# A change to a kernel

A Trainium2 kernel in raw Bass. Each change is traced through the code before it is run; then its result is given, and at the end why.

## The kernel

This version passes the check below. Parts that the changes do not touch are left out, as marked.

~~~python
import math
from contextlib import ExitStack
import concourse.bass as bass
from concourse import mybir
from concourse.alu_op_type import AluOpType as ALU
F32 = mybir.dt.float32
U32 = mybir.dt.uint32
I32 = mybir.dt.int32
ACT = mybir.ActivationFunctionType
AX = mybir.AxisListType.X
P = 128
LN_EPS = 1e-5
TOP_K = 8
# ... lines 14 to 25 left out
ORDER_C = [
    (1, "post", "va3", "dve"), (1, "own", "v10", "act"), (1, "own", "v11", "dve"),
# ... lines 28 to 80 left out
        for _, kind, x, of in self.order:
# ... lines 82 to 85 left out
    def out(self, j, name):
        if isinstance(j, int) and j < 0:
            return 0
        kind = next(k for _, k, x, _ in self.order if x == name)
        return self.before(j + {"pre": -1, "post": 1, "own": 0}[kind], name) + 1
    def run(self, hooks, i, h, par, first=False, last=False):
        for slot, kind, name, _ in self.order:
# ... lines 93 to 100 left out
def walk(eng, n_seq, body):
    body(0, 0, True, False)
    body(1, 1, False, False)
    with eng.Fori(1, n_seq // 2 - 1) as pair:
# ... lines 105 to 108 left out
def bcast(v, n, p=P):
    return v.rearrange("(o n) -> o n", o=1).to_broadcast([p, n])
# ... lines 111 to 114 left out
def experts_shape(t):
    NB, NQ, _ = t["x"].shape
    E = t["L1_ffn_W_up"].shape[0]
    cap = -(-NB * NQ // P) * P + P
    tiles = (TOP_K * NB * NQ + (P - 1) * E) // P
# ... lines 120 to 123 left out
    NB, NQ, D = t["x"].shape
    H = 16
# ... lines 126 to 142 left out
        chosen=sb("chosen", [NQ, E]),
# ... lines 144 to 149 left out
    NB, NQ, D = t["x"].shape
# ... lines 151 to 164 left out
        NB, NQ, D = t["x"].shape
# ... lines 166 to 170 left out
def load_sequence(sp, t, to, j, par, x_free=None, ctx_free=None):
# ... lines 172 to 182 left out
def setup(nc, t, w, bank, first):
    NB, NQ, D = t["x"].shape
    H, CC = 16, D // P
    DK0 = D // H
    E = t["L1_ffn_W_up"].shape[0]
    with ExitStack() as es:
# ... lines 189 to 193 left out
        CAP, _ = experts_shape(t)
# ... lines 195 to 329 left out
def layer0_phase(nc, t, w, bank, arriving, x1pre_d, ctxT_d, rows_d):
    x, ctx = t["x"], t["ctx_512"]
    NB, NQ, D = x.shape
    NK = ctx.shape[1]
    H, CC = 16, D // P
# ... lines 335 to 340 left out
    uses = Lanes(ORDER_A, NB)
# ... lines 342 to 368 left out
    with ExitStack() as es:
# ... lines 370 to 379 left out
        xln, x1ln = sb("xln", [NQ, D]), sb("x1ln", [NQ, D])
# ... lines 381 to 383 left out
        CAP, _ = experts_shape(t)
# ... lines 385 to 399 left out
        lane_full, lane_free = ({lane: sem(f"{lane}_lane_{a}") for lane in lane_bank} for a in ("full", "free"))
        x_stats, x_rstd, x_normed, xres_ready = sem("x_stats"), sem("x_rstd"), sem("x_normed"), sem("xres_ready")
        y_stats, y_rstd, y_normed = sem("y_stats"), sem("y_rstd"), sem("y_normed")
        spare_set, updated, padded, cf_made = sem("spare_set"), sem("updated"), sem("padded"), sem("cf_made")
        def wait_kept(eng, i, n):
            by_dve, by_act = kept(i, n)
            wait(eng, kept_dve, by_dve)
            wait(eng, kept_act, by_act)
        def freed(eng, j, name):
            wait(eng, lane_free[uses.lane[name]], uses.out(j, name))
        with nc.Block() as block:
            @block.sync
            def _(sp):
                def load(j, par):
                    def x_free():
                        wait(sp, x_normed, j - 1)
                        wait(sp, xres_ready, j - 1)
                    load_sequence(sp, t, arriving, j, par, x_free, lambda: freed(sp, j - 2, "ctxT"))
                def store(p):
                    freed(sp, p, "h_in")
                    sp.dma_start(seq(x1pre_d, p), stage[:]).then_inc(stored, 16)
# ... lines 421 to 434 left out
                def body(i, par, first, last):
                    if not (isinstance(i, int) and i + 2 >= NB):
                        load(i + 2, par)
                    if not last:
                        pass_on(i + 1)
                    if not first:
                        store(i - 1)
# ... lines 442 to 446 left out
                store(NB - 1)
# ... lines 448 to 452 left out
            def _(pe):
# ... lines 454 to 473 left out
                def left(mm, name):
                    mm.then_inc(lane_full[uses.lane[name]], 1)
# ... lines 476 to 557 left out
                hooks = {"xT": transposed("xT", xln, x_normed), "ctxT": ctx_transposed, "wo": wo, "lnT": transposed("lnT", x1ln, y_normed),
# ... lines 559 to 596 left out
                mm.then_inc(lane_full["act"], 1)
            def full(eng, lane, n):
                eng.wait_ge(lane_full[lane], n + 1)
                return lane_bank[lane]
            def room_in_pT(eng, i, n):
                wait(eng, lane_full["dve"], uses.out(i - 1, f"va{n // 8}"))
            @block.scalar
            def _(act):
# ... lines 605 to 612 left out
                def keep_turned(i, n):
                    act.wait_ge(turned, H * i + n + 1)
                    room_in_pT(act, i, n)
                    nc.scalar.copy(pT[:, n % PT_RING, :], pt_bank[n % 2][:, :KC * NQ]).then_inc(kept_act, 1)
                def keep_lnT(p, par, n):
                    misc = full(act, "act", n)
                    nc.scalar.copy(flat(x1T[:]), misc[:, :CC * NQ]).then_inc(lane_free["act"], 1)
# ... lines 620 to 625 left out
                def inverse(v):
                    def f(p, par, n):
                        misc = full(act, "act", n)
                        freed(act, p - 1, f"va{v}")
                        nc.scalar.copy(rT[:, v, :], misc[:, :NQ]).then_inc(lane_free["act"], 1)
# ... lines 631 to 640 left out
                def h_into(p, par, n):
                    misc = full(act, "act", n)
                    wait(act, stored, 16 * p)
                    nc.scalar.copy(stage[:, D:2 * D], misc[:NQ, :D]).then_inc(lane_free["act"], 1)
# ... lines 645 to 672 left out
            def _(dve):
# ... lines 674 to 681 left out
                def inverse(i, par, v):
# ... lines 683 to 687 left out
                    nc.vector.tensor_copy(rexp[:, v, :].rearrange("q (h d) -> q h d", d=DK),
                                          rinv[:, heads].unsqueeze(2).to_broadcast([NQ, H // NV, DK])).then_inc(expanded, 1)
# ... lines 690 to 695 left out
                def moments(src, st, j, counted):
                    nc.vector.bn_stats(st[:, 0:6], src).then_inc(counted, 1)
                    wait_apart(dve, counted, 3 * j + 1, spare)
                    nc.vector.bn_aggr(st[:, 6:8], st[:, 0:6]).then_inc(counted, 1)
                    dve.wait_ge(counted, 3 * j + 2)
                    nc.vector.tensor_scalar(st[:, 8:9], st[:, 7:8], LN_EPS, None, ALU.add).then_inc(counted, 1)
# ... lines 702 to 712 left out
                def norm_y(p):
                    norm(stage[:, 0:D], x1ln, stats[:, 1, :], p, y_rstd, y_normed)
# ... lines 715 to 721 left out
                def keep_v(cs):
                    def f(j, par, n):
# ... lines 724 to 726 left out
                        wait(dve, lane_full["dve"], uses.out(j - 2, "va1"))
# ... lines 728 to 742 left out
                def keep_q(j, par, n):
# ... lines 744 to 746 left out
                    for e in range(2):
                        ins = nc.vector.scalar_tensor_tensor(out=qT[par][:, :, e, :], in0=both, scalar=w["half"][:, e:e + 1],
                                                             in1=w["bq0h"][:, e, :].unsqueeze(2).to_broadcast([P, CC, NQ]),
# ... lines 750 to 820 left out
            def _(pool):
                def power(st, j, counted, rstd):
                    pool.wait_ge(counted, 3 * j + 3)
# ... lines 824 to 835 left out
                nc.gpsimd.memset(nowhere[:, D:D + 1], float(NB * NQ * TOP_K)).then_inc(nowhere_made, 1)
# ... lines 837 to 852 left out
def layer1_phase(nc, t, w, bank, x1pre_d, ctxT_d, rows_d, x3_d, wdn, wup, table_d, table, beyond, all_landed, in_wq):
    x, ctx = t["x"], t["ctx_512"]
    NB, NQ, D = x.shape
    NK = ctx.shape[1]
    H, CC = 16, D // P
# ... lines 858 to 865 left out
    uses = Lanes(ORDER_C, NB)
# ... lines 867 to 873 left out
    N_PLACED = 5 + TOP_K
# ... lines 875 to 882 left out
    for one, other in ([("xT", "q0"), ("xT", "q1"), ("va3", "wo"), ("wo", "lnT"), ("lnT", "router"), ("lnT", "shared_up"),
# ... lines 884 to 889 left out
    with ExitStack() as es:
# ... lines 891 to 906 left out
        x1ln = sb("x1ln", [NQ, D])
        xT, x1T = sb("xT", [P, CC, NQ]), sb("x1T", [P, CC, NQ])
        stage, x3 = sb("stage", [NQ, D]), sb("x3", [NQ, D])
# ... lines 910 to 916 left out
        placing, w8 = sb("placing", [NQ, 2 + TOP_K, E]), sb("w8", [NQ, 2 * TOP_K])
        slot_w = sb("slot_w", [NQ, TOP_K])
        ids = es.enter_context(nc.sbuf_tensor("ids", [NQ, TOP_K], U32))
        numbers = es.enter_context(nc.sbuf_tensor("numbers", [NQ, TOP_K], I32))
        rows = sb("rows", [NQ, TOP_K, D + 2])
        rows_last = flat(pT[:])[:NQ, :TOP_K * (D + 2)].rearrange("q (k d) -> q k d", k=TOP_K)
        ids_last, slot_w_last = in_wq([NQ, TOP_K]).bitcast(U32), in_wq([NQ, TOP_K])
        CAP, N = experts_shape(t)
        CH = -(-N // P)
# ... lines 926 to 931 left out
        overlaps = flat(pT[:])[:, TOP_K * (D + 2):TOP_K * (D + 2) + CH * P]
        counted, made, tau_made, spread = sem("counted"), sem("made"), sem("tau_made"), sem("spread")
# ... lines 934 to 939 left out
        lane_full, lane_free = ({lane: sem(f"{lane}_lane_{a}") for lane in lane_bank} for a in ("full", "free"))
        x_stats, x_rstd, x_normed, xres_ready = sem("x_stats"), sem("x_rstd"), sem("x_normed"), sem("xres_ready")
        y_stats, y_rstd, y_normed = sem("y_stats"), sem("y_rstd"), sem("y_normed")
        spare_set, prob_padded = sem("spare_set"), sem("prob_padded")
        h_in_ready, h_ready, x2_ready = sem("h_in_ready"), sem("h_ready"), sem("x2_ready")
        routed, sig_exp, kept_rows = sem("routed"), sem("sig_exp"), sem("kept_rows")
        placed, scattered, shared, shared_exp = sem("placed"), sem("scattered"), sem("shared"), sem("shared_exp")
        wdn_in, numbered, renumbered, weighted = sem("wdn_in"), sem("numbered"), sem("renumbered"), sem("weighted")
        def wait_kept(eng, i, n):
            by_dve, by_act = kept(i, n)
            wait(eng, kept_dve, by_dve)
            wait(eng, kept_act, by_act)
        def freed(eng, j, name):
            wait(eng, lane_free[uses.lane[name]], uses.out(j, name))
        def all_freed(eng, j, *names):
            for of in lane_bank:
                mine = [name for name in names if uses.lane[name] == of]
                if mine:
                    freed(eng, j, later(*mine))
        with nc.Block(no_gpsimd_drain=True) as block:
            @block.sync
            def _(sp):
                def load(j, par):
                    wait(sp, x_normed, j - 1)
                    wait(sp, xres_ready, j - 1)
                    sp.dma_start(xt[par][:], seq(x1pre_d, j)).then_inc(x_in[par], 16)
                    all_freed(sp, j - 2, *(f"k{p}" for p in range(PAIRS)), *(f"v0{c}" for c in range(KC)))
                    all_freed(sp, j - 2, *(f"v1{c}" for c in range(KC)))
                    sp.dma_start(ctxT[par][:], ctxT_d[bass.ds(j, 1)].rearrange("o p k -> (o p) k")).then_inc(ctx_in[par], 16)
                def store(p):
                    freed(sp, p, "shared_down")
                    sp.dma_start(seq(x3_d, p), x3[:]).then_inc(x3_out, 16)
                load(0, 0)
                load(1, 1)
                for e in range(0, E, 8):
                    sp.dma_start(wdn[:, e:e + 8, :], t["L1_ffn_W_down"][e:e + 8].rearrange("e p d -> p e d")).then_inc(wdn_in, 16)
                def body(i, par, first, last):
                    if not (isinstance(i, int) and i + 2 >= NB):
                        load(i + 2, par)
                    if not first and not last:
                        store(i - 1)
                for i in range(NB):
                    body(i, i % 2, i == 0, i == NB - 1)
                def experts_up(group):
                    e = 16 * group
                    for c in range(CC):
                        sp.dma_start(wup[:, e:e + 16, c * P:(c + 1) * P],
# ... lines 987 to 995 stand in the diff
                experts_up(3)
                sp.wait_ge(made, N_TABLE)
                sp.dma_start(table_d.rearrange("(c p) k -> p c k", p=P), tab).then_inc(tab_out, 16)
                sp.wait_ge(tab_out, 16)
                sp.dma_start(table, table_d.rearrange("(o n) k -> o (n k)", o=1)).then_inc(tab_in, 16)
                store(NB - 1)
                sp.wait_ge(wdn_in, 16 * (E // 8))
                sp.wait_ge(x3_out, 16 * NB)
                sp.wait_ge(wup_in, 16 * (E // 16) * CC)
                sp.wait_ge(tab_in, 16)
            @block.tensor
            def _(pe):
                def scores(i, par, g):
                    wait(pe, exped, H * i + 4 * g)
                    all_freed(pe, i, f"q{g // 2}", f"k{2 * g}", f"k{2 * g + 1}")
                    for r in range(4):
                        rows_of = slice(DK * (r % 2), DK * (r % 2) + DK)
                        p = 2 * g + r // 2
                        pe.matmul(s_bank[r][:NQ, :NK], qT[par][rows_of, p, :], kT[par][rows_of, p, :],
                                  start=True, stop=True).then_inc(scored, 1)
                def turn(i, n):
                    wait_kept(pe, i, n - 1)
                    pe.wait_ge(exped, H * i + n + 1)
                    for c in range(KC):
                        mm = pe.transpose(pt_bank[n % 2][:, c * NQ:(c + 1) * NQ],
                                          prob[:, n % RING, c * P:(c + 1) * P], ident[:NQ, :NQ])
                    mm.then_inc(turned, 1)
                def lane(name, n):
                    wait(pe, lane_free[uses.lane[name]], n)
                    return lane_bank[uses.lane[name]]
                def other_lane(name, j, before):
                    if uses.lane[before] != uses.lane[name]:
                        freed(pe, j, before)
                def left(mm, name):
                    mm.then_inc(lane_full[uses.lane[name]], 1)
# ... lines 1031 to 1114 left out
                hooks = {"xT": transposed("xT", xln, x_normed), "wo": wo, "lnT": transposed("lnT", x1ln, y_normed),
# ... lines 1116 to 1122 left out
                pe.wait_ge(prob_padded, 1)
                scores(0, 0, 0)
                def next_scores(i, par, g, last):
                    if g + 1 < NT:
                        scores(i, par, g + 1)
                    elif not last:
                        scores(i + 1, 1 - par, 0)
                def body(i, par, first, last):
                    for g in range(NT):
                        n = 4 * g
                        uses.run(hooks, i, n, par, first, last)
                        next_scores(i, par, g, last)
                        uses.run(hooks, i, n + 1, par, first, last)
                        turn(i, n)
                        turn(i, n + 1)
                        uses.run(hooks, i, n + 2, par, first, last)
                        turn(i, n + 2)
                        turn(i, n + 3)
                        uses.run(hooks, i, n + 3, par, first, last)
                for i in range(NB):
                    body(i, i % 2, i == 0, i == NB - 1)
                def count():
                    pe.wait_ge(exped, H * NB)
                    pe.matmul(bank[0][:, :E], w["ones"][:NQ, :], w["chosen"][:], start=True, stop=False)
                    pe.matmul(bank[0][:, :E], w["ones"][:NQ, :], rt[:, 4, :], start=False, stop=True).then_inc(counted, 1)
                rank_alone = hooks["rank"]
                def rank_and_count(p, par, n):
                    rank_alone(p, par, n)
                    count()
                hooks["rank"] = rank_and_count
                uses.run(hooks, NB, None, 0, last=True)
                for c in range(CH):
                    pe.wait_ge(made, N_MADE - CH + c + 1)
# ... lines 1156 to 1162 stand in the diff
                return lane_bank[lane]
            def valued(eng, i, g):
                wait(eng, lane_full["dve"], uses.out(i, f"va{g}"))
            def room_in_pT(eng, i, n):
                g = n // 4 - PT_RING // 4
                valued(eng, i if g >= 0 else i - 1, g % NT)
            def room_in_vals(eng, j, half):
                valued(eng, j - 1, 2 * half + 1)
            @block.scalar
            def _(act):
                def exponentials(i, par, n):
                    r = n % 4
                    act.wait_ge(maxed, H * i + n + 1)
                    if n == 0:
                        wait(act, inverted, NT * (i - 1))
                    wait(act, turned, H * i + n + 1 - RING)
                    nc.scalar.activation(prob[:, n % RING, :NK], s_bank[r][:NQ, :NK], ACT.Exp, bias=nmax[:, r:r + 1],
                                         accum_out=rsum[:, par, n:n + 1]).then_inc(exped, 1)
                def keep_turned(i, n):
                    act.wait_ge(turned, H * i + n + 1)
                    room_in_pT(act, i, n)
                    nc.scalar.copy(pT[:, n % PT_RING, :], pt_bank[n % 2][:, :KC * NQ]).then_inc(kept_act, 1)
                def q(g):
                    def f(j, par, n):
                        misc = full(act, "act", n)
                        wait(act, scored, H * (j - 1))
                        nc.scalar.activation(flat(qT[par][:, 4 * g:4 * g + 4, :]), misc[:, :4 * NQ], ACT.Copy,
                                             scale=float(DK) ** -0.5).then_inc(lane_free["act"], 1)
                    return f
                def k(p):
                    def f(j, par, n):
                        misc = full(act, "act", n)
                        wait(act, scored, H * (j - 1))
                        nc.scalar.copy(kT[par][:, p, :], misc[:, :NK]).then_inc(lane_free["act"], 1)
                    return f
                def v(half, c):
                    def f(j, par, n):
                        misc = full(act, "act", n)
                        room_in_vals(act, j, half)
                        nc.scalar.copy(vals[:KEYS[c][1], c, half * HALF:(half + 1) * HALF], misc[:KEYS[c][1], :HALF]).then_inc(lane_free["act"], 1)
                    return f
                def inverse(g):
                    def f(p, par, n):
                        misc = full(act, "act", n)
                        freed(act, p if g >= 2 else p - 1, f"va{(g - 2) % NT}")
                        nc.scalar.copy(rT[:, g % 2, :], misc[:, :2 * NQ]).then_inc(lane_free["act"], 1)
# ... lines 1209 to 1216 left out
                def shared_exps(p, par, n):
                    misc = full(act, "act", n)
                    wait(act, shared, 3 * p)
                    nc.scalar.copy(z[:], misc[:, :NQ]).then_inc(lane_free["act"], 1)
                    act.wait_ge(lane_free["act"], n + 1)
                    nc.scalar.activation(sig[:, 0, :], z[:], ACT.Exp, scale=-1.0).then_inc(shared_exp, 1)
                hooks = {f"q{g}": q(g) for g in range(2)} | {f"k{p}": k(p) for p in range(PAIRS) if uses.lane[f"k{p}"] == "act"}
                hooks |= {f"v{half}{c}": v(half, c) for half in range(2) for c in range(KC) if uses.lane[f"v{half}{c}"] == "act"} | {f"r{g}": inverse(g) for g in range(NT)}
                hooks |= {"router": lambda p, par, n: sigmoid_exp(p), "shared_up": shared_exps}
                tanh_h(0)
                uses.run(hooks, -1, None, 1, first=True)
                for n in range(4):
                    exponentials(0, 0, n)
                def next_exponentials(i, par, n, last):
                    if n + 4 < H:
                        exponentials(i, par, n + 4)
                    elif not last:
                        exponentials(i + 1, 1 - par, n + 4 - H)
                def tanhs(i, n, last):
                    if n == 0 and not last:
                        tanh_h(i + 1)
                def body(i, par, first, last):
                    for g in range(NT):
                        n = 4 * g
                        tanhs(i, n, last)
                        uses.run(hooks, i, n, par, first, last)
                        next_exponentials(i, par, n, last)
                        tanhs(i, n + 1, last)
                        uses.run(hooks, i, n + 1, par, first, last)
                        keep_turned(i, n)
                        keep_turned(i, n + 1)
                        next_exponentials(i, par, n + 1, last)
                        tanhs(i, n + 2, last)
                        uses.run(hooks, i, n + 2, par, first, last)
                        next_exponentials(i, par, n + 2, last)
                        next_exponentials(i, par, n + 3, last)
                        tanhs(i, n + 3, last)
                        uses.run(hooks, i, n + 3, par, first, last)
                        keep_turned(i, n + 2)
# ... lines 1256 to 1261 stand in the diff
                def maximum(i, n):
                    r = n % 4
                    dve.wait_ge(scored, H * i + n + 1)
                    nc.vector.tensor_reduce(nmax[:, r:r + 1], s_bank[r][:NQ, :NK], AX, ALU.max, negate=True).then_inc(maxed, 1)
                def keep_turned(i, n):
                    dve.wait_ge(turned, H * i + n + 1)
                    room_in_pT(dve, i, n)
                    nc.vector.tensor_copy(pT[:, n % PT_RING, :], pt_bank[n % 2][:, :KC * NQ]).then_inc(kept_dve, 1)
                def inverse(i, par, g):
                    heads = slice(4 * g, 4 * g + 4)
                    dve.wait_ge(exped, H * i + 4 * g + 4)
                    nc.vector.reciprocal(rinv[:, heads], rsum[:, par, heads]).then_inc(inverted, 1)
                    dve.wait_ge(inverted, NT * i + g + 1)
                    freed(dve, i if g >= 2 else i - 1, f"r{(g - 2) % NT}")
                    nc.vector.tensor_copy(rexp[:, g % 2, :].rearrange("q (h d) -> q h d", d=DK),
                                          rinv[:, heads].unsqueeze(2).to_broadcast([NQ, 4, DK])).then_inc(expanded, 1)
                def normalise(g):
                    def f(i, par, n):
                        misc = full(dve, "dve", n)
                        freed(dve, i, f"r{g}")
                        nc.vector.tensor_tensor(flat(oT[par][:, 2 * g:2 * g + 2, :]), misc[:, :2 * NQ], rT[:, g % 2, :],
                                                ALU.mult).then_inc(lane_free["dve"], 1)
                    return f
                def moments(src, st, j, counted):
                    nc.vector.bn_stats(st[:, 0:6], src).then_inc(counted, 1)
                    wait_apart(dve, counted, 3 * j + 1, spare)
                    nc.vector.bn_aggr(st[:, 6:8], st[:, 0:6]).then_inc(counted, 1)
                    dve.wait_ge(counted, 3 * j + 2)
                    nc.vector.tensor_scalar(st[:, 8:9], st[:, 7:8], LN_EPS, None, ALU.add).then_inc(counted, 1)
                def norm(src, dst, st, j, rstd, done):
                    dve.wait_ge(rstd, j + 1)
                    nc.vector.tensor_scalar(dst[:], src, st[:, 6:7], st[:, 9:10], ALU.subtract, ALU.mult).then_inc(done, 1)
                def h_sum(j, par):
# ... lines 1295 to 1309 left out
                def norm_y(p):
                    wait(dve, kept_rows, p)
                    norm(stage[:], x1ln, stats[:, 1, :], p, y_rstd, y_normed)
# ... lines 1313 to 1353 left out
                def choose(p):
                    step = counter(routed, N_ROUTER, p, 2)
                    step(nc.vector.max(rts[:, 0:TOP_K], rt[:, 2, :]))
                    step(nc.vector.match_replace(rt[:, 3, :], rts[:, 0:TOP_K], rt[:, 2, :], GONE))
# ... lines 1358 to 1370 left out
                def place_in(p, par, n):
# ... lines 1372 to 1376 left out
                    step(nc.vector.max(w8[:, 0:TOP_K], placing[:, 1, :]), False)
                def pick(p, ks):
                    for k in ks:
                        nc.vector.scalar_tensor_tensor(out=placing[:, 2 + k, :], in0=placing[:, 1, :], scalar=w8[:, k:k + 1], in1=rt[:, 6, :],
                                                       op0=ALU.is_equal, op1=ALU.mult,
                                                       accum_out=w8[:, TOP_K + k:TOP_K + k + 1]).then_inc(placed, 1)
                def place_end(p):
                    nc.vector.tensor_tensor(w["chosen"][:], w["chosen"][:], rt[:, 4, :], ALU.add).then_inc(placed, 1)
                    if p < NB - 1:
                        wait(dve, scattered, 16 * TOP_K * p)
                    nc.vector.tensor_scalar(ids[:] if p < NB - 1 else ids_last, w8[:, 0:TOP_K], -1.0, None, ALU.add).then_inc(placed, 1)
                    dve.wait_ge(placed, N_PLACED * p + N_PLACED - 1)
                    nc.vector.tensor_scalar(slot_w[:] if p < NB - 1 else slot_w_last, w8[:, TOP_K:], g_tanh[:NQ, 3:4], None, ALU.mult).then_inc(placed, 1)
# ... lines 1390 to 1397 left out
                def keep_x3(p, par, n):
                    misc = full(dve, "dve", n)
                    wait(dve, x3_out, 16 * p)
                    nc.vector.scalar_tensor_tensor(out=x3[:], in0=misc[:NQ, :D], scalar=g_tanh[:NQ, 3:4],
# ... lines 1402 to 1408 left out
                parts_y = [(2, moments_y), (4, norm_y), (9, choose), (11, sigmoids), (12, weigh), (9, shared_silu),
                           (15, lambda p: pick(p, range(0, 2))), (14, lambda p: pick(p, range(2, 6))),
                           (13, lambda p: pick(p, range(6, 8))), (15, place_end)]
# ... lines 1412 to 1463 left out
                def tile_counts():
                    dve.wait_ge(counted, 1)
                    dve.wait_ge(tau_made, 1)
                    step(nc.vector.memset(final[:, E:], float(E * CAP)))
                    step(nc.vector.tensor_copy(tau, tau_i))
                    step(nc.vector.tensor_scalar(tiles_i[:, 0, :], bank[0][:, :E], float(P - 1), None, ALU.add))
                    step(nc.vector.tensor_scalar(final[:, :E], bank[0][:, :E], -float(P), 0.0, ALU.add, ALU.max))
                    step(nc.vector.scalar_tensor_tensor(out=final[:, :E], in0=final[:, :E], scalar=-1.0, in1=w["region"][:], op0=ALU.add, op1=ALU.add))
                def tile_table():
                    step(nc.vector.tensor_scalar(tiles_i[:, 1, :], tiles_i[:, 0, :], P.bit_length() - 1, None, ALU.arith_shift_right))
                    step(nc.vector.tensor_copy(tiles, tiles_i[:, 1, :]))
                    step(nc.vector.tensor_tensor_scan(upto, w["ones"][:, :E], tiles, 0.0, ALU.mult, ALU.add))
                    step(nc.vector.tensor_scalar(ahead, tiles, -float(P), float(CAP), ALU.mult, ALU.add))
                    step(nc.vector.tensor_tensor(more, final[:, 1:], final[:, :E], ALU.subtract))
                    for c in range(CH):
                        for to, of in enumerate((w["ones"][:, :E], ahead, more)):
                            step(nc.vector.scalar_tensor_tensor(out=picked, in0=upto, scalar=tau[:, c:c + 1], in1=of,
                                                                op0=ALU.is_le, op1=ALU.mult, accum_out=found[:, to, c:c + 1]))
                    step(nc.vector.tensor_scalar(tab[:, :, 0], found[:, 0, :], float(E - 1), None, ALU.min))
                    step(nc.vector.scalar_tensor_tensor(out=found[:, 3, :], in0=tau, scalar=float(P), in1=found[:, 1, :], op0=ALU.mult, op1=ALU.add))
                    step(nc.vector.scalar_tensor_tensor(out=found[:, 2, :], in0=found[:, 2, :], scalar=final[:, 0:1], in1=found[:, 3, :],
                                                        op0=ALU.add, op1=ALU.min))
                    step(nc.vector.tensor_copy(tab[:, :, 1], found[:, 2, :]))
                    assert done[0] == N_TABLE
                def overlapped():
                    step(nc.vector.tensor_scalar(all_landed, upto[0:1, E - 1:E], float(RESULTS), None, ALU.add))
                    step(nc.vector.tensor_tensor(found[:, 3, :], found[:, 3, :], found[:, 2, :], ALU.subtract))
                    for c in range(CH):
                        step(nc.vector.tensor_scalar(overlaps[:, c * P:(c + 1) * P], ident[:], found[:, 3, c:c + 1], None, ALU.mult))
                    assert done[0] == N_MADE
                    dve.wait_ge(spread, 1)
                    nc.vector.tensor_scalar(beyond, bank[1][:, :CH * P], tau[:, 0:1], float(NOWHERE), ALU.is_gt, ALU.mult)
                done = [0]
                post("va3")
                post("wo")
                moments_y(p)
                norm_y(p)
                post("lnT")
                post("router")
                choose(p)
# ... lines 1504 to 1512 stand in the diff
                overlapped()
            @block.gpsimd
            def _(pool):
                def power(st, j, counted, rstd):
                    pool.wait_ge(counted, 3 * j + 3)
                    nc.gpsimd.tensor_tensor(st[:, 9:10], st[:, 8:9], w["neg_half"][:NQ, :], ALU.pow).then_inc(rstd, 1)
                def residual_x(j, par):
                    pool.wait_ge(x2_ready, j + 1)
                    freed(pool, j - 2, "wo")
                    nc.gpsimd.tensor_tensor(xres[par][:], xt[par][:, 0:D], w["tgbo"][1][:NQ, :], ALU.add).then_inc(xres_ready, 1)
                def fill(p):
                    pool.wait_ge(y_normed, p + 1)
                    wait(pool, scattered, 16 * TOP_K * p)
                    nc.gpsimd.tensor_copy(rows[:, :, 0:D], x1ln[:].unsqueeze(1).to_broadcast([NQ, TOP_K, D])).then_inc(kept_rows, 1)
                    if not (isinstance(p, int) and p == 0):
                        nc.gpsimd.tensor_scalar(rows[:, :, D], rows[:, :, D], float(NQ * TOP_K), None, ALU.add).then_inc(renumbered, 1)
                def weighted_rows(p):
                    if not (isinstance(p, int) and p == 0):
                        pool.wait_ge(renumbered, p)
                    pool.wait_ge(kept_rows, p + 1)
                    pool.wait_ge(placed, N_PLACED * (p + 1))
                    nc.gpsimd.tensor_copy(rows[:, :, D + 1], slot_w[:]).then_inc(weighted, 1)
                    pool.wait_ge(weighted, p + 1)
                def spaced(p, k):
                    pool.wait_ge(exped, H * (p + 2) + 6 + 5 * k // 4)
                def scatter(p, ks, apart=True):
                    for k in ks:
                        if apart:
                            spaced(p, k)
                        nc.gpsimd.indirect_dma_start(rows_d, bass.IndirectOffsetOnAxis(ap=ids[:, k:k + 1], axis=0),
                                                     rows[:, k, :], None).then_inc(scattered, 16)
                def before(j, par):
                    power(stats[:, 0, :], j, x_stats, x_rstd)
                    residual_x(j, par)
                def after(p):
                    power(stats[:, 1, :], p, y_stats, y_rstd)
                    if not (isinstance(p, int) and p == 0):
                        weighted_rows(p - 1)
                        scatter(p - 1, range(TOP_K))
                    fill(p)
                nc.gpsimd.iota(numbers[:], pattern=[[1, TOP_K]], base=0, channel_multiplier=TOP_K).then_inc(numbered, 1)
                pool.wait_ge(numbered, 1)
                nc.gpsimd.tensor_copy(rows[:, :, D], numbers[:]).then_inc(numbered, 1)
                pool.wait_ge(numbered, 2)
                before(0, 0)
                def body(i, par, first, last):
                    if not last:
                        before(i + 1, 1 - par)
                    if not first:
                        after(i - 1)
                for i in range(NB):
                    body(i, i % 2, i == 0, i == NB - 1)
                p = NB - 1
                nc.gpsimd.iota(tau_i, pattern=[[P, CH]], base=0, channel_multiplier=1).then_inc(tau_made, 1)
                weighted_rows(p - 1)
# ... lines 1568 to 1580 stand in the diff
                for k in range(TOP_K):
                    nc.gpsimd.indirect_dma_start(rows_d, bass.IndirectOffsetOnAxis(ap=ids_last[:, k:k + 1], axis=0),
                                                 rows_last[:, k, :], None).then_inc(scattered, 16)
                pool.wait_ge(scattered, 16 * TOP_K * NB)
def expert_phase(nc, t, w, bank, rows_d, results_d, x3_d, out, table, beyond, all_landed, wup, wdn):
    NB, NQ, D = t["x"].shape
    E = t["L1_ffn_W_up"].shape[0]
    CAP, N = experts_shape(t)
    RB = 8
    TURN = 16
    RES = RESULTS
    DEST = 16
    HID, STAGE, DOWN = 4, 4, 4
    CC = D // P
    with ExitStack() as es:
        def sem(name):
            return es.enter_context(nc.semaphore(name))
        def sb(name, shape):
            return es.enter_context(nc.sbuf_tensor(name, shape, F32))
        LATE = N - TURN + 2
        xr = sb("xr", [P, RB, D + 2])
        in_wo, in_wk, in_wv = pieces(w["wo1"]), pieces(w["wk1"]), pieces(w["wv1"])
        staged_w = [w["tgbo"][0][:], w["tgbo"][1][:], w["cf"][:], in_wo([P, D])]
        xrT = [flat(w["sup"][:]), w["sdn"][:]]
        hidT = in_wo([P, HID, P])
        LATE_IN_WO = 4
        xr_late = [in_wo([P, D + 2]) for _ in range(LATE_IN_WO)]
        xr_late += [sb(f"xr_late{n}", [P, D + 2])[:] for n in range(N - LATE - LATE_IN_WO)]
        res = [of([P, D]) for of in (in_wk, in_wv) for _ in range(RES // 2)]
        x_in = [sem(f"rows_in{b}") for b in range(RB)]
        late_in = [sem(f"late_rows_in{b}") for b in range(N - LATE)]
        res_out = [sem(f"results_out{b}") for b in range(RES)]
        x_turned, xT_out, upped, silued = sem("x_turned"), sem("xT_out"), sem("upped"), sem("silued")
# ... lines 1614 to 1616 left out
        OWN = NB * NQ // P
        RUN, GAP = 4 * D, 8
        GROUP = RUN // D
        assert OWN * P == NB * NQ and OWN % GROUP == 0 and TOP_K * D == 2 * RUN
        in_wup, in_wdn = pieces(wup), pieces(wdn)
        EACH = E * D // (2 * (RUN + GAP))
        got = [of([P, 2, RUN + GAP]) for of in (in_wup, in_wdn) for _ in range(EACH)]
        GOT = len(got)
        x3 = sb("x3_in", [P, OWN // GROUP, RUN + GAP])
        x3_here, written = sem("x3_here"), sem("written")
# ... lines 1627 to 1634 left out
        def pe_sums(n):
            return sum(on_pe(m) for m in range(n))
        def summed_by(n):
            return (piled, pe_sums(n + 1)) if on_pe(n) else (added, dve_sums(n + 1))
        results = results_d.rearrange("(p t h k) d -> p t h (k d)", p=P, t=OWN, h=2)
        groups = "b q d -> (b q d)"
        x3_rows = x3_d.rearrange(groups).rearrange("(p g r) -> p g r", p=P, r=RUN)
        out_rows = out.rearrange(groups).rearrange("(p g r) -> p g r", p=P, r=RUN)
        def tiles(body):
            def f(eng):
                for b in range(TURN):
                    body(b, b)
                with eng.Fori(1, N // TURN - 1) as m:
                    for b in range(TURN):
                        body(m * TURN + b, b)
                for b in range(TURN):
                    body(N - TURN + b, b)
            return f
        def inside(n):
            return not isinstance(n, int) or 0 <= n < N
        def late(n):
            return isinstance(n, int) and n >= LATE
        def rows_of(n, b):
            return xr_late[n - LATE] if late(n) else xr[:, b % RB, :]
        def passes(n, b, ring):
            return (n - b % ring) * (16 // ring)
        def from_table(engine, n, column, most):
            return nc.values_load(table[0:1, bass.ds(n * 2 + column, 1)], engines=(engine,), min_val=0, max_val=most,
                                  skip_runtime_bounds_check_because="the table is made with a minimum against this bound")
        with nc.Block() as block:
            @block.sync
            def _(sp):
                def load(n, b):
# ... lines 1668 to 1686 stand in the diff
                    if n >= GOT:
                        by, done = summed_by(n - GOT)
                        sp.wait_ge(by, done)
                    sp.dma_start(got[n % GOT][:, :, :RUN], results[:, n]).then_inc(arrived[n % GOT], 16)
            @block.gpsimd
            def _(pool):
                for n in range(N):
                    pool.wait_ge(res_made, n + 1)
                    nc.gpsimd.indirect_dma_start(results_d, bass.IndirectOffsetOnAxis(ap=dest[:, n % DEST:n % DEST + 1], axis=0),
                                                 res[n % RES], None, bounds_check=results_d.shape[0] - 1,
                                                 oob_is_err=False).then_inc(res_out[n % RES], 16)
                for b in range(RES):
                    pool.wait_ge(res_out[b], 16 * (N // RES))
                for b in range(RES):
                    nc.gpsimd.memset(nothing[:, b:b + 1], 0.0).then_inc(res_made, 1)
            @block.tensor
            def _(pe):
                def turn_rows(n, b):
                    if late(n):
                        pe.wait_ge(late_in[n - LATE], 16)
                    else:
                        pe.wait_ge(x_in[b], passes(n, b, RB) + 16)
                    for c in range(CC):
                        mm = pe.transpose(bank[b % 2][:, c * P:(c + 1) * P], rows_of(n, b)[:, c * P:(c + 1) * P], ident[:])
                    mm.then_inc(x_turned, 1)
                def up(n, b):
                    pe.wait_ge(xT_out, n + 1)
                    pe.wait_ge(w_staged, n + 1)
                    for c in range(CC):
                        mm = pe.matmul(bank[2 + b % 2][:, :P], staged_w[b % STAGE][:, c * P:(c + 1) * P],
                                       xrT[b % 2][:, c * P:(c + 1) * P], start=(c == 0), stop=(c == CC - 1))
                    mm.then_inc(upped, 1)
                def down(n, b, e):
# ... lines 1720 to 1723 left out
                def round(base):
# ... lines 1725 to 1729 left out
                    for b in range(TURN):
# ... lines 1731 to 1745 left out
                with nc.tensor.Fori(1, N // TURN - 1) as m:
                    round(m * TURN)
                round(N - TURN)
                down(N - 1, (N - 1) % RB, from_table(mybir.EngineType.PE, N - 1, 0, E - 1))
                pe.wait_ge(xT_out, N)
                pe.wait_ge(x3_here, 16 * (OWN // GROUP))
                for n in range(OWN):
# ... lines 1753 to 1757 left out
                    pe.matmul(to, ident[:], x3[:, n // GROUP, n % GROUP * D:(n % GROUP + 1) * D], start=True, stop=False)
                    for h in range(2):
                        for k in range(GROUP):
                            mm = pe.matmul(to, ident[:], one[:, h, k * D:(k + 1) * D], start=False, stop=(h == 1 and k == GROUP - 1))
                    mm.then_inc(piled, 1)
            @block.vector
            def _(dve):
# ... lines 1765 to 1774 left out
                dve.wait_ge(x3_here, 16 * (OWN // GROUP))
                for n in range(OWN):
# ... lines 1777 to 1780 left out
                    nc.vector.tensor_tensor(one[:, 0, :RUN], one[:, 0, :RUN], one[:, 1, :RUN], ALU.add).then_inc(summed, 1)
                    dve.wait_ge(summed, mine + 1)
                    nc.vector.tensor_tensor(one[:, 0, :2 * D], one[:, 0, :2 * D], one[:, 0, 2 * D:RUN], ALU.add).then_inc(summed, 1)
                    dve.wait_ge(summed, mine + 2)
                    nc.vector.tensor_tensor(one[:, 0, :D], one[:, 0, :D], one[:, 0, D:2 * D], ALU.add).then_inc(summed, 1)
                    to = x3[:, n // GROUP, n % GROUP * D:(n % GROUP + 1) * D]
# ... lines 1787 to 1789 left out
            def _(act):
                def stage_weights(n, b):
                    wait(act, upped, n + 1 - STAGE)
                    e = from_table(mybir.EngineType.Activation, n, 0, E - 1)
                    nc.scalar.copy(staged_w[b % STAGE], wup[:, bass.ds(e, 1), :].rearrange("p o d -> p (o d)")).then_inc(w_staged, 1)
# ... lines 1795 to 1812 left out
                keep_result(N - 1, RB - 1)
                half = GROUP // 2
                def keep_sums(first, end):
                    for n in range(first, end):
                        if on_pe(n):
                            act.wait_ge(piled, pe_sums(n + 1))
                            nc.scalar.copy(x3[:, n // GROUP, n % GROUP * D:(n % GROUP + 1) * D],
# ... lines 1820 to 1822 left out
                for g in range(OWN // GROUP):
                    if g < OWN // GROUP - 1:
                        keep_sums(g * GROUP, (g + 1) * GROUP)
                        act.dma_start(out_rows[:, g], x3[:, g, :RUN]).then_inc(written, 16)
                    else:
                        for a in range(2):
                            keep_sums(g * GROUP + a * half, g * GROUP + (a + 1) * half)
                            act.dma_start(out_rows[:, g, a * half * D:(a + 1) * half * D],
                                          x3[:, g, a * half * D:(a + 1) * half * D]).then_inc(written, 16)
                act.wait_ge(written, 16 * (OWN // GROUP + 1))
def build_kernel(nc, t, out):
    NB, NQ, D = t["x"].shape
    E = t["L1_ffn_W_up"].shape[0]
    CAP, N = experts_shape(t)
    x1pre_d = nc.dram_tensor("x1_and_h_in", [NB, NQ, 2 * D], F32).ap()
    ctxT_d = nc.dram_tensor("context_turned", [NB, t["ctx_512"].shape[2], t["ctx_512"].shape[1]], F32).ap()
    x3_d = nc.dram_tensor("x3", [NB, NQ, D], F32).ap()
    rows_d = nc.dram_tensor("expert_rows", [E * CAP + P, D + 2], F32).ap()
    results_d = nc.dram_tensor("expert_results", [NB * NQ * TOP_K, D], F32).ap()
    table_d = nc.dram_tensor("tile_table", [-(-N // P) * P, 2], I32).ap()
# ... lines 1843 to 1881 left out
~~~

## The check

Each version is built for the chip and then run in the instruction-level simulator with its race detector on. The run must end, and the outputs must be finite and agree with the reference within bounds. A version can fail by a data race, a semaphore race, a deadlock, NaN or inf, wrong values, a read of memory that it has not written, or a refusal by the build. The simulator fills memory that was never written with NaN and refuses most reads of bytes that still belong to an earlier tile. The race detector takes semaphore waits and drains, with what follows from them, as order. Queue order serves between TensorE's matmuls and transposes, except in the row-tile case below; on another engine it does not order a compute instruction's write after an earlier compute instruction's read, whatever the distance. It also counts as data races, when nothing orders them, two engines on one PSUM bank and 32-partition quadrant, reads included; two matmuls from different row tiles of one tiling mode into one bank and quadrant; and two Pool instructions in which different Q7 cores both read or both write the same 16 partitions, the cores being counted from each operand's start partition. A wait on an engine's compute instruction covers its earlier compute instructions. Most reads of SBUF or PSUM bytes last written under another tensor's name are refused, padding included.

## Change 1, to the kernel above

~~~diff
--- before.py
+++ after.py
@@ -987,9 +987,9 @@
                                      t["L1_ffn_W_up"][e:e + 16, c * P:(c + 1) * P, :].rearrange("e p f -> p e f")).then_inc(wup_in, 16)
                 sp.wait_ge(scored, H * (NB - 1))
                 experts_up(0)
-                store(NB - 2)
                 sp.wait_ge(scored, H * NB)
                 experts_up(1)
+                store(NB - 2)
                 sp.wait_ge(turned, H * NB)
                 experts_up(2)
                 sp.wait_ge(lane_full["dve"], uses.out(NB - 1, "va3"))
@@ -1156,7 +1156,7 @@
                     mm = pe.matmul(bank[1][:, c * P:(c + 1) * P], w["ones"][:], overlaps[:, c * P:(c + 1) * P], start=True, stop=True)
                 mm.then_inc(spread, 1)
                 pe.wait_ge(weighted, NB)
-                for _ in range(70):
+                for _ in range(24):
                     pe.transpose(bank[0][:, :P], ident[:], ident[:])
             def full(eng, lane, n):
                 eng.wait_ge(lane_full[lane], n + 1)
@@ -1256,6 +1256,10 @@
                         keep_turned(i, n + 3)
                 for i in range(NB):
                     body(i, i % 2, i == 0, i == NB - 1)
+                act.wait_ge(y_normed, NB)
+                wait_kept(act, NB - 1, H)
+                act.wait_ge(lane_full["dve"], uses.out(NB - 1, "va3"))
+                nc.scalar.copy(rows_last[:, :, 0:D], x1ln[:].unsqueeze(1).to_broadcast([NQ, TOP_K, D])).then_inc(kept_rows, 1)
                 uses.run(hooks, NB, None, 0, last=True)
             @block.vector
             def _(dve):
@@ -1504,9 +1508,9 @@
                 sigmoids(p)
                 weigh(p)
                 post("rank")
-                tile_counts()
                 pick(p, range(TOP_K))
                 place_end(p)
+                tile_counts()
                 tile_table()
                 shared_silu(p)
                 post("shared_down")
@@ -1568,13 +1572,9 @@
                 scatter(p - 1, range(TOP_K // 2), apart=False)
                 power(stats[:, 1, :], p, y_stats, y_rstd)
                 scatter(p - 1, range(TOP_K // 2, TOP_K), apart=False)
-                wait_kept(pool, p, H)
-                pool.wait_ge(lane_full["dve"], uses.out(p, "va3"))
-                pool.wait_ge(y_normed, p + 1)
-                nc.gpsimd.tensor_copy(rows_last[:, :, 0:D], x1ln[:].unsqueeze(1).to_broadcast([NQ, TOP_K, D])).then_inc(kept_rows, 1)
+                pool.wait_ge(kept_rows, p + 1)
                 nc.gpsimd.tensor_scalar(rows_last[:, :, D], rows[:, :, D], float(NQ * TOP_K), None, ALU.add).then_inc(renumbered, 1)
                 pool.wait_ge(renumbered, p)
-                pool.wait_ge(kept_rows, p + 1)
                 pool.wait_ge(placed, N_PLACED * (p + 1))
                 nc.gpsimd.tensor_copy(rows_last[:, :, D + 1], slot_w_last).then_inc(weighted, 1)
                 pool.wait_ge(weighted, p + 1)
@@ -1668,19 +1668,17 @@
                     wait(sp, res_made, n - RB + 1)
                     row = from_table(mybir.EngineType.SP, n, 1, E * CAP)
                     sp.dma_start(xr[:, b % RB, :], rows_d[bass.ds(row, P), :]).then_inc(x_in[b % RB], 16)
-                for b in range(TURN):
-                    load(b, b)
-                    g = b - (TURN - OWN // GROUP)
-                    if g >= 0:
-                        sp.dma_start(x3[:, g, :RUN], x3_rows[:, g]).then_inc(x3_here, 16)
-                for n in range(LATE, N):
+                def load_late(n):
                     row = from_table(mybir.EngineType.SP, n, 1, E * CAP)
                     sp.dma_start(xr_late[n - LATE], rows_d[bass.ds(row, P), :]).then_inc(late_in[n - LATE], 16)
-                with nc.sync.Fori(1, N // TURN - 1) as m:
-                    for b in range(TURN):
-                        load(m * TURN + b, b)
-                for n in range(N - TURN, LATE):
+                for n in range(LATE):
                     load(n, n % TURN)
+                    if n % TURN == TURN - 1:
+                        g = n // TURN
+                        if g < N - LATE:
+                            load_late(LATE + g)
+                        if g % 2 == 0 and g // 2 < OWN // GROUP:
+                            sp.dma_start(x3[:, g // 2, :RUN], x3_rows[:, g // 2]).then_inc(x3_here, 16)
                 landed = sp.value_load(all_landed[0:1, 0:1], min_val=TOP_K * NB * NQ // P + RES, max_val=N + RES)
                 sp.wait_ge(res_made, landed)
                 for n in range(OWN):
~~~

### Trace

1. Hunks in order.
 - SP, layer 1 tail: `store(NB - 2)` moves below `sp.wait_ge(scored, H * NB)` and `experts_up(1)`. Touches x3, x3_out, wup_in.
 - PE tail: transposes into `bank[0][:, :P]` go from 70 to 24.
 - ACT tail: a new copy of x1ln into `rows_last[:, :, 0:D]` (bytes of pT), with three waits and one `kept_rows` increment.
 - DVE tail: `tile_counts()` moves from before `pick` to after `place_end(p)`. Touches bank[0], final, tau, tiles_i, `w["chosen"]`, counted, placed, made.
 - Pool tail: the rows_last copy and its three waits are removed, and `kept_rows >= p + 1` moves up.
 - SP, expert phase: loads fully unrolled, with late rows and x3 loads spread over the turns. Touches xr, xr_late, x3, x_in, late_in, x3_here.

2. Store move. In `body`, stores run for i = 1..NB-2, so p = 0..NB-3, then NB-2, then NB-1. The order and the x3_out counts are unchanged. Could the later store starve something that SP now waits for first? The store gates `wait(dve, x3_out, 16 * p)` in `keep_x3`. For p = NB-2 that needs 16*(NB-2), given by stores 0..NB-3, already issued. For p = NB-1 it needs the moved store, but that call is DVE's tail `post("shared_down")`, after every score. `scored >= H * NB` does not depend on it. `experts_up(1)` still follows the same scored wait. Closed.

3. PE transposes. bank[0] is read on DVE by `tile_counts`: `tiles_i[:, 0, :], bank[0][:, :E]` and `final[:, :E], bank[0][:, :E]`. Formerly `weighted >= NB` covered those reads through `placed`. With `tile_counts` after `place_end`, that chain no longer reaches them. Do the transposes now collide with the reads? Before them PE runs `pe.wait_ge(made, N_MADE - CH + c + 1)` up to c = CH-1, that is made >= N_MADE. Those counts come from `overlapped()`, later on DVE than `tile_counts`, and a wait on an instruction covers its earlier ones. DVE's last PSUM read, `beyond`, is in bank[1]. The count 24 against 70 changes no value that is read. Closed.

4. ACT copy, legality. ScalarE reads and writes SBUF, and the input is a free-dimension broadcast of an fp32 tile starting at partition 0. The output is the same view of pT that Pool wrote before. Nothing illegal.

5. ACT copy, order against pT. pT is written by ACT's `keep_turned` and read by PE. `wait_kept(act, NB - 1, H)` covers the ACT writes, and `lane_full["dve"]` at `uses.out(NB - 1, "va3")` covers the last PE read. `y_normed >= NB` covers the x1ln write. Pool then writes column D of rows_last after `kept_rows >= p + 1`, which follows the ACT copy and so inherits its waits. Closed.

6. ACT copy, deadlock. It stands before `uses.run(hooks, NB, ...)` on ACT. Does y_normed >= NB need a tail hook of ACT? DVE must first pass `post("va3")`, whose `normalise` waits `freed(dve, i, "r3")`, an ACT copy. If r3 were a post hook, ACT would block itself. The list opens `ORDER_C = [ (1, "post", "va3", "dve")`, and `uses.run` walks it in order, so no post entry precedes va3. PE must produce r3 ahead of va3's consumer, so r3 belongs to the "own" hooks of body NB-1. After va3 come `wo`, `moments_y` and Pool's `power`. Pool reaches `power` after `weighted_rows(p - 1)` and half a scatter, which need only placed for NB-2. The ACT tail hooks router and shared_up follow lnT, which itself needs y_normed. No cycle in the printed lines.

7. kept_rows has two incrementing engines now: Pool's `fill` NB-1 times, ACT once. Could ACT's increment stand in for a Pool one? DVE's `norm_y(NB-1)` waits kept_rows >= NB-1, and only afterwards does y_normed reach NB, which ACT awaits. So all Pool increments precede ACT's, and the wait for NB can be met only by ACT's. Pool's `weighted_rows(p - 1)` wait for NB-1 follows its own fill. Closed.

8. DVE reordering, against PE's `count()`. PE's last rank hook is `rank_alone(p, par, n)` and then `count()`:
 `pe.matmul(bank[0][:, :E], w["ones"][:NQ, :], w["chosen"][:], start=True, stop=False)`, followed by the rt[:, 4, :] matmul with `.then_inc(counted, 1)`.
 So PE reads `w["chosen"]` after the rank result is signalled. `place_end` writes it:
 `nc.vector.tensor_tensor(w["chosen"][:], w["chosen"][:], rt[:, 4, :], ALU.add)`.
 What orders that write after the PE read?
 Before the change: `post("rank")`, `tile_counts()` with `dve.wait_ge(counted, 1)`, `pick`, `place_end`. The counted wait stood ahead of the write.
 After: `post("rank")`, `pick`, `place_end`, and only then `tile_counts()` with the wait.

9. Search for another edge. `post("rank")` awaits the rank lane, filled by the matmul of `rank_alone`; that covers earlier PE instructions, not the two count matmuls behind it. `pick` contains no wait. `place_end` has none before its first instruction: the scattered wait comes after it and is skipped for p = NB-1, and the placed wait is DVE's own. Part of `place_in` is left out, but it also serves every earlier sequence, when counted is still 0 because `count()` runs once in the tail, so an unconditional counted wait there is impossible. Nothing printed supplies the edge.

10. Effect. Eight picks usually give PE time for two small matmuls, so the sum may come out right. If DVE were first, rt[:, 4, :] would be added twice, inflating counts. The race detector needs only the missing order: a PE read and a DVE write of the same chosen bytes. `count()` also waits `exped >= H * NB`, long satisfied, which does not order DVE.

11. Pool tail. The three removed waits are carried by the ACT copy behind `kept_rows >= p + 1`. `renumbered >= p` and `weighted` are unchanged. The column D and D+1 writes touch different columns. Closed.

12. Expert loads. For n in 0..LATE-1, `load(n, n % TURN)` keeps the slot n % 8 and the wait `res_made >= n - 7`. LATE = N - 14, so n % 16 == 15 gives g = 0..N/16-2, and 14 late tiles need N >= 240. With E = 64 from four groups of 16, the printed tiles formula is 8*OWN + 63, with its rounding left out; for OWN = 32 and N = 320, g runs 0..18 and covers all 14. The x3 pieces need g up to 2*(OWN/4 - 1) = 14, also covered. The actual NB and NQ are not printed, so this stays conditional. Late buffers are written once, and PE waits `late_in`; no new race there.

13. Weighing. The missing edge of step 8 holds on every schedule and occurs in layer 1's tail, ahead of the expert phase. The conditional coverage in step 12 would act only later. The forecast is a data race on `w["chosen"]` between PE's count matmul and DVE's accumulating add.

Verdict before the run: it fails with a data race (chance of passing: 6 in 100).

### Result

The version failed with a data race.

~~~text
RaceCondition: Single-core race (core 0)
WRITE(chosen) without proper synchronization with prior op READ(chosen) which is PE instruction #10644, but this WRITE is only synchronized with PE instructions through #10643.
Prior Instruction I-24824 :  PE Matmult wait:S[exped_1]>=512 out=[dt.float32@bank0_set:[[512, 128], [1, 64]]] in=[dt.float32@chosen_set:[[64, 112], [1, 64]], dt.float32@ones_set:[[128, 112], [1, 128]]] start_tensor_calc=True stop_tensor_calc=False tile_size=(128, 128) tile_position=(0, 0) 
Current Instruction I-34881 : DVE TensorTensor out=[dt.float32@chosen_set:[[64, 112], [1, 64]]] in=[dt.float32@chosen_set:[[64, 112], [1, 64]], dt.float32@rt_1_set+256:[[512, 112], [1, 64]]] op=AluOpType.add  update:S[placed_1]++1
~~~

## Trying a fix

Steps 8 and 9 found this fault. The message's READ(chosen), PE #10644, is the `start=True` matmul of `count()`, which waits `exped` 512; its WRITE is the first add in `place_end`. DVE is synchronized only through PE #10643, so a `counted` wait must precede that call.

~~~diff
--- before.py
+++ after.py
@@ -1510,4 +1510,5 @@
                 post("rank")
                 pick(p, range(TOP_K))
+                dve.wait_ge(counted, 1)
                 place_end(p)
                 tile_counts()
~~~

The second count matmul increments `counted`, and waiting on it covers the first, so both reads end before the add. The picks still precede `tile_counts()`. PE reaches `count()` directly after the rank result without needing `placed`, so no new cycle appears. What remains is a fault hidden behind this one, in left-out aliases or in the unrolled SP loads of the expert phase; that risk is moderate. Chance of passing: 85 in 100.

The patched version passed the check.

The pass confirms that a `counted` wait ahead of `place_end(p)` supplies the missing edge; the patched version was not run on a chip. The patch cures the fault. It gives up letting `place_end(p)` run beside the count matmuls, and holds `ids_last` and `slot_w_last` back too, though only the `chosen` write needs the wait. The picks keep their overlap, and the wait in `tile_counts()` is now redundant.

## Why change 1 failed

The deciding rule is that a write must be ordered after an earlier read of the same bytes on another engine, here by a semaphore wait. The race detector applies it, and the Trainium skill's architecture overview states that engines run in parallel and synchronise only through semaphores. Before the change, the wait inside `tile_counts()` stood ahead of the write. A chip is exposed too: if DVE wrote first, `rt[:, 4, :]` would be counted twice. How often that would happen there was not run.

The trace in hindsight. Steps 8 and 9 decided it, and they hold. Step 6 leans on left-out order entries for where r3 and the later hooks sit, and step 10's remark that the picks usually give PE time is a guess. The message's `exped` wait of 512 gives NB = 32 and its 112 partitions give NQ, so OWN = 28, not the 32 that step 12 tried; the formula there gives 287 tiles before the left-out rounding, above its threshold of 240. The patched version keeps every move of the change and passes, which bears out the outcomes of steps 2 to 7, 11 and 12 in the simulator. No second fault showed.

To carry over. When a block that contains a semaphore wait is moved later on its engine, list every read and write it now lets go first, and check each against conflicting accesses on other engines that no remaining wait covers, such as those an engine issues after its last awaited signal. A read against a read conflicts only where the check or the skill's pages name it, as in one PSUM bank and quadrant.
